# A change to a kernel

A Trainium2 kernel in raw Bass. Each change is traced through the code before it is run; then its result is given, and at the end why.

## The inputs

From the reference program:

~~~python
kernel_name = 'mk_adaln_attn_ffn_d2_seqx_r4_0ed9b6'
~~~

The reference program's inputs, by name, type and shape:

~~~text
x: float32 [4, 512, 512]
fside_BxSxS_0: float32 [4, 512, 512]
cond_512: float32 [4, 128]
L0_cond_w: float32 [512]
L0_cond_u: float32 [512]
L0_attn_Wq: float32 [512, 2048]
L0_attn_Wk: float32 [512, 2048]
L0_attn_Wv: float32 [512, 2048]
L0_attn_Wg: float32 [512, 48]
L0_attn_Wo: float32 [2048, 512]
L0_cond2_w: float32 [512]
L0_cond2_u: float32 [512]
L0_ffn_router_w: float32 [8, 512]
L0_ffn_gate_w: float32 [8, 352, 512]
L0_ffn_up_w: float32 [8, 352, 512]
L0_ffn_down_w: float32 [8, 512, 352]
L1_cond_w: float32 [512]
L1_cond_u: float32 [512]
L1_attn_w_attn: float32 [512, 1536]
L1_attn_b_attn: float32 [1536]
L1_attn_w_proj: float32 [512, 512]
L1_attn_b_proj: float32 [512]
L1_cond2_w: float32 [512]
L1_cond2_u: float32 [512]
L1_ffn_W0: float32 [2048, 512]
L1_ffn_bias0: float32 [2048]
L1_ffn_W1: float32 [512, 2048]
L1_ffn_bias1: float32 [512]
~~~

## The kernel

This version passes the check below. Parts that the changes do not touch are left out, as marked.

~~~python
from contextlib import ExitStack
import numpy as np
import concourse.bass as bass
from concourse import mybir
ALU = mybir.AluOpType
ACT = mybir.ActivationFunctionType
AX = mybir.AxisListType.X
F32 = mybir.dt.float32
F16 = mybir.dt.float16
BF16 = mybir.dt.bfloat16
I32 = mybir.dt.int32
P = 128
B, T, C = 4, 512, 512
CC = C // P
TT = T // P
# ... lines 16 to 21 left out
H0, D0 = 16, 128
NBLK, BLK = 8, 64
# ... lines 24 to 26 left out
E, I = 8, 352
KI = (I + P - 1) // P
NT = B * TT
SLOT_TILES = NT + E - 1
# ... lines 31 to 73 left out
class Wkv:
    def __init__(self, k, ctx, name, tiles, slots):
        nc = k.nc
        self.k, self.tiles = k, tiles
        def sb(n, s):
            return ctx.enter_context(nc.sbuf_tensor(f"{name}_{n}", s, F32))
# ... lines 80 to 97 left out
    def act_prepare(self, act, tile, u, loads):
        act.wait_ge(self.loaded[tile], loads * 16)
        if not (isinstance(u, int) and u == 0):
            act.wait_ge(self.s["euk"], u)
        act.activation(self.ek_raw[:], self.kt[tile][:], ACT.Exp).then_inc(self.s["ek_raw"], 1)
    def act_log(self, act, u, slot, b, n, stores):
        act.wait_ge(self.s["den"], u + 1)
        if not (isinstance(stores, int) and stores == 0):
# ... lines 106 to 113 left out
    def pool_prepare(self, pool, tile, u, p=None):
        s = self.s
        if p is not None:
            pool.wait_ge(s["ek"], p + 1)
            pool.tensor_tensor(self.ekv[:], self.ek[:], self.kt[tile][:], ALU.mult).then_inc(s["ekv"], 1)
        pool.wait_ge(s["euk"], u + 1)
        pool.tensor_tensor(self.eukv[:], self.euk[:], self.kt[tile][:], ALU.mult).then_inc(s["eukv"], 1)
    def join(self, eng, u, slot, stores):
        s = self.s
        eng.wait_ge(s["back"], u * 2 + 1)
        eng.tensor_tensor(self.bwd[:, 0, :], self.bwd[:, 0, :], self.euk[:], ALU.add).then_inc(s["den"], 1)
        eng.wait_ge(s["back"], u * 2 + 2)
        eng.wait_ge(s["eukv"], u + 1)
        if not (isinstance(stores, int) and stores == 0):
            eng.wait_ge(self.stored[slot], stores * 16)
        eng.tensor_tensor(self.nl[slot][:, 0, :], self.bwd[:, 1, :], self.eukv[:], ALU.add).then_inc(s["num"], 1)
    def dve_prepare(self, dve, u, b, n, p=None):
        s = self.s
        if p is not None:
            dve.wait_ge(s["ek_raw"], p + 1)
            if not (isinstance(p, int) and p == 0):
                dve.wait_ge(s["ekv"], p)
            dve.tensor_scalar(self.ek[:], self.ek_raw[:], EXP30, TINY, ALU.min, ALU.max).then_inc(s["ek"], 1)
        if not (isinstance(u, int) and u == 0):
            dve.wait_ge(s["num"], u)
        dve.tensor_scalar(self.euk[:], self.ek_raw[:], self.constant("eu", b, n), self.constant("cap", b, n),
                          ALU.mult, ALU.min).then_inc(s["euk"], 1)
    def dve_sums(self, dve, u, b, n, p):
# ... lines 142 to 144 left out
        dve.tensor_tensor_scan(self.fwd[:, 0, :], dec, self.ek[:], 0.0, ALU.mult, ALU.add).then_inc(s["scan"], 1)
        dve.wait_ge(s["ekv"], p + 1)
        dve.tensor_tensor_scan(self.fwd[:, 1, :], dec, self.ekv[:], 0.0, ALU.mult, ALU.add).then_inc(s["scan"], 1)
        dve.wait_ge(s["scan"], u * 2 + 2)
        dve.tensor_scalar(self.tail[:], self.fwd[:, :, T - 1], self.constant("beyond", b, n), None,
                          ALU.mult).then_inc(s["tail"], 1)
        dve.wait_ge(s["tail"], u + 1)
        if not (isinstance(u, int) and u == 0):
            dve.wait_ge(s["ln"], u)
            dve.wait_ge(s["num"], u)
        for m in range(2):
            dve.tensor_tensor_scan(self.bwd[:, m, ::-1], dec, self.fwd[:, m, ::-1], self.tail[:, m:m + 1],
                                   ALU.mult, ALU.add).then_inc(s["back"], 1)
def guarded_log(dve, out, la, lsig):
    return dve.scalar_tensor_tensor(out=out, in0=la, scalar=LOG_GUARD, in1=lsig, op0=ALU.max, op1=ALU.add)
def conditioned(dve, out, num, fomd, inverse):
    return dve.scalar_tensor_tensor(out=out, in0=num, scalar=fomd, in1=inverse, op0=ALU.mult, op1=ALU.mult)
def wkv_setup(k):
# ... lines 163 to 166 left out
    with ExitStack() as tmp:
        def sb(n, s):
            return tmp.enter_context(nc.sbuf_tensor("ws_" + n, s, F32))
# ... lines 170 to 175 left out
        with nc.Block() as block:
# ... lines 177 to 192 left out
            def _(dve):
# ... lines 194 to 199 left out
                step.inc(dve.tensor_reduce(csum[:], cond[:], AX, ALU.add))
                dve.wait_ge(act_step, 4)
                step.inc(dve.tensor_scalar(halff[:], tf[:], 0.5, 0.5, ALU.mult, ALU.add))
                then(dve.tensor_scalar(factor[:], tf[:], 0.2, 0.8, ALU.mult, ALU.add))
                for i in range(B):
                    m = dve.tensor_scalar(w["decay"][:, i, :], dk[:], halff[:, i:i + 1], DECAY_MAX, ALU.mult, ALU.min)
                then(m)
                then(dve.tensor_scalar(flat(less), flat(w["decay"]), -1.0, 1.0, ALU.mult, ALU.add))
                then(dve.scalar_tensor_tensor(out=flat(w["omd"]), in0=flat(w["decay"]), scalar=1.0, in1=flat(less),
                                              op0=ALU.add, op1=ALU.mult))
                then(dve.reciprocal(flat(inv), flat(w["omd"])))
                dve.tensor_tensor(flat(w["beyond"]), flat(w["decay"]), flat(inv), ALU.mult)
                dve.tensor_tensor(w["eu"][:], inv[:], eu[:].unsqueeze(1).to_broadcast([P, B, UNITS]), ALU.mult)
                dve.tensor_scalar(flat(w["cap"]), flat(inv), EXP30, None, ALU.mult)
                then(dve.tensor_tensor(w["fomd"][:], w["omd"][:],
                                       factor[:].unsqueeze(2).to_broadcast([P, B, UNITS]), ALU.mult))
def layer0_attn(k):
    nc, d = k.nc, k.d
    G = H0 // CC
    with ExitStack() as ctx:
        def sb(n, s, dt=F32):
            return ctx.enter_context(nc.sbuf_tensor("a0_" + n, s, dt))
# ... lines 222 to 225 left out
        wg = sb("wg", [P, CC, 3 * H0])
        wg16 = sb("wg16", [P, 2, CC, 3 * H0], F16)
# ... lines 228 to 233 left out
        of = sb("of", [P, T])
# ... lines 235 to 238 left out
        qk = sb("qk", [P, 2, T])
        ksum = sb("ksum", [P, NBLK])
        v = sb("v", [P, 2, TT, D0])
        gate_raw = sb("gate_raw", [P, TT, 3 * H0])
        gate = sb("gate", [P, H0, 3, TT])
        seen = sb("seen", [P, TT])
        wmask = sb("wmask", [P, 3 * BLK])
        cmask = sb("cmask", [P, TT, NBLK])
        nmax = sb("nmax", [P, 2, TT])
        cmax = sb("cmax", [P, TT])
        sums = sb("sums", [P, 3, TT])
        rsum = sb("rsum", [P, 3, TT])
        coef = sb("coef", [P, 3, TT])
        sw = sb("sw", [P, TT, 3 * BLK])
        ewn = sb("ewn", [P, TT, 3 * BLK])
        sc = sb("sc", [P, TT, NBLK])
        sc2 = sb("sc2", [P, TT, NBLK])
        ec = sb("ec", [P, TT, NBLK])
        pc = sb("pc", [P, TT, NBLK])
        pt = sb("pt", [P, 3, 512])
        tt_ = sb("tt_", [P, 3, 512])
        ps = [ctx.enter_context(nc.psum_tensor(f"ps0_s{i}", [P, 512], F32)) for i in range(3)]
        psq = [ctx.enter_context(nc.psum_tensor(f"ps0_q{i}", [P, 512], F32)) for i in range(2)]
        psv = ctx.enter_context(nc.psum_tensor("ps0_v", [P, 512], F32))
        pso = ctx.enter_context(nc.psum_tensor("ps0_o", [P, 512], F32))
        psg = ctx.enter_context(nc.psum_tensor("ps0_g", [P, 512], F32))
        s = {n: k.sem("a0_" + n) for n in (
# ... lines 266 to 272 stand in the diff
        wkv = Wkv(k, ctx, "wkv0", 2, PER)
        wo_raw = (acc, sb("wo_raw", [P, G, C]))
        def cols(t, j, lo=0, hi=None):
            bank, c0 = score_columns(j)
            hi = P * (j + 1) if hi is None else hi
            return t[bank][:, c0 + lo:c0 + hi] if isinstance(t, list) else t[:, bank, c0 + lo:c0 + hi]
        def win(t, j):
            return cols(t, j, max(0, P * j - WIN))
        def wcols(t, j):
            lo = 0 if j else WIN
            return t[:, j, lo:] if len(t.shape) == 3 else t[:, lo:]
        def ynew(part, c, n):
            if isinstance(n, int) and n < CC:
                return y16[:, part, c, :]
            return ynext[:, part, bass.ds(c, 1), :].rearrange("p a n -> p (a n)")
        def wo_part(part, c):
            return wo16[:, part, bass.ds(c, 1)].rearrange("p a h n -> p (a h) n")
        def o_part(group, part, i):
            return o16[:, bass.ds(group, 1), part, i, :].rearrange("p a n -> p (a n)")
        def group_units(b, c):
            return (b * CC + c) * PER + CC, (b * CC + c) * 2 + CC
        def unit_of(b, c, i):
            if i == PER:
                return ((b * CC + c + 1) // CC + 1) % B, (c + 1) % CC * LAYERS
            return ((b + 1) % B, c * LAYERS) if i == 0 else (b, c * LAYERS + i)
        kept = nc.dram_tensor("wqkv0_split", [H0 + 1] + list(w16.shape[:1]) + list(w16.shape[2:]), F16)
        def pairs(b, c, i):
            return b * (H0 // 2) + c * (G // 2) + (i // 2 + 1)
# ... lines 301 to 310 left out
        with nc.Block() as block:
            @block.sync
            def _(sp):
# ... lines 314 to 323 left out
                def all_kept():
                    for i in range(2):
                        sp.wait_ge(s[f"w_kept{i}"], 16 * (H0 // 2 + 1 - i))
# ... lines 327 to 330 left out
                def move_y(b):
                    sp.wait_ge(s["vproj"], b * H0)
# ... lines 333 to 338 left out
                def zero_slots(it):
                    rows = (SLOT_TILES + 1) * P // (B * CC)
                    dst = d["slot_x"][bass.ds(it * rows, rows), :].rearrange("(p r) c -> p r c", r=2)
                    if isinstance(it, int) and it == 0:
# ... lines 343 to 349 left out
                def group(b, c, first, output_before):
                    if output_before:
                        move_y(b)
                    for i in range(G):
                        if i == 0:
                            x_chunk((b + 1) % B, c, (b + 1) * CC + c)
                        if isinstance(b, int):
                            other = (i + 1) % 2
                            sp.wait_ge(s[f"w_ready{other}"], 16 * pairs(b, c, i + 1))
                            weights((c * G + (i + 2)) % H0)
                            keep(c * G + (i + 1), other)
                        else:
                            fetch(b * H0 + c * G + (i + 2), (c * G + (i + 2)) % H0, i % 2)
# ... lines 363 to 387 left out
                for i in range(2):
                    sp.wait_ge(s[f"w_ready{i}"], 16 * (B * H0 // 2 + 1))
# ... lines 390 to 392 left out
            def _(pool):
                pool.memset(zeros[:], 0.0).then_inc(s["const"], 1)
                pool.memset(wmask[:], 0.0).then_inc(s["const"], 1)
                pool.memset(cmask[:], 0.0).then_inc(s["const"], 1)
                pool.memset(seen[:], 1.0 / BLK).then_inc(s["const"], 1)
                pool.wait_ge(s["const"], 4)
                pool.affine_select(out=wmask[:], in_=wmask[:], compare_op=ALU.is_ge, fill=NEG, base=0,
                                   pattern=[[1, 3 * BLK]], channel_multiplier=-1).then_inc(s["const"], 1)
                pool.wait_ge(s["const"], 5)
                pool.affine_select(out=wmask[:], in_=wmask[:], compare_op=ALU.is_ge, fill=NEG, base=WIN,
                                   pattern=[[-1, 3 * BLK]], channel_multiplier=1).then_inc(s["const"], 1)
                pool.affine_select(out=cmask[:], in_=cmask[:], compare_op=ALU.is_ge, fill=NEG, base=1 - BLK,
                                   pattern=[[P, TT], [-BLK, NBLK]], channel_multiplier=1).then_inc(s["const"], 1)
                pool.affine_select(out=seen[:], in_=seen[:], compare_op=ALU.is_ge, fill=0.0, base=1 - BLK,
# ... lines 407 to 410 left out
                def o_low(g, group, i):
                    pool.wait_ge(s["o_hi"], g + 1)
                    pool.tensor_tensor(o_part(group, 1, i), of[:], o_part(group, 0, i), ALU.subtract).then_inc(s["o_lo"], 1)
# ... lines 414 to 416 left out
                def rope(g, n):
                    pool.wait_ge(s["swapped"], g * 2 + n + 1)
                    pool.tensor_tensor(rb[:, n, :], rb[:, n, :], rot[:, 2 * n + 1, :],
                                       ALU.mult).then_inc(s["roped"], 1)
                    pool.wait_ge(s["cosed"], g * 2 + n + 1)
                    pool.wait_ge(s["roped"], g * 2 + n + 1)
                    pool.tensor_tensor(qk[:, n, :], ra[:, n, :], rb[:, n, :], ALU.add).then_inc(s["q_sb"], 1)
# ... lines 424 to 426 left out
                for c in range(CC):
# ... lines 428 to 430 left out
                    if c == CC - 1:
                        y_low(c, c)
                        pool.wait_ge(s["ylo"], CC)
                        pool.sem_inc(s["y_here"], 16)
# ... lines 435 to 439 left out
                def group(b, c, first, output_before):
                    u, p = group_units(b, c)
                    for i in range(G):
                        g = b * H0 + c * G + i
                        rope(g, 1)
# ... lines 445 to 458 left out
                        rope(g + 1, 0)
                        if isinstance(b, int):
                            split(g + 2, i % 2)
                rope(0, 0)
                run(pool, group, lambda: o_low(B * H0 - 1, (B * CC - 1) % 2, G - 1))
            @block.scalar
            def _(act):
# ... lines 466 to 470 left out
                def sigmoid(out, x, steps, before, done, scale=-1.0):
                    act.activation(out, x, ACT.Exp, scale=scale).then_inc(steps, 1)
                    act.wait_ge(steps, before + 1)
                    act.activation(out, out, ACT.Ln, bias=1.0).then_inc(steps, 1)
                    act.wait_ge(steps, before + 2)
                    act.activation(out, out, ACT.Exp, scale=-1.0).then_inc(done, 1)
                def y_log(n):
                    act.wait_ge(s["x_loaded"], n * 16 + 16)
                    if not (isinstance(n, int) and n == 0):
# ... lines 480 to 516 left out
                def exps(g):
                    for bank, tiles in BANK_TILES:
                        act.wait_ge(s["nmax"], g * 3 + bank + 1)
                        for j in tiles:
                            act.activation(cols(ps, j), cols(ps, j), ACT.Exp, bias=nmax[:, 0, j:j + 1],
                                           accum_out=sums[:, 1, j:j + 1]).then_inc(s["expd"], 1)
                            act.activation(wcols(ewn, j), wcols(sw, j), ACT.Exp, bias=nmax[:, 1, j:j + 1],
                                           scale=-1.0, accum_out=sums[:, 2, j:j + 1]).then_inc(s["expd"], 1)
                    act.wait_ge(s["cmp_step"], g * CMP_STEPS + 2)
                    act.activation(ec[:], sc2[:], ACT.Exp).then_inc(s["cmp_e"], 1)
                def turn(g, group, i):
                    for m in range(3):
                        act.wait_ge(s["turned"], g * 3 + m + 1)
                        w = 256 if m == 2 else 512
                        act.activation(tt_[:, m, 0:w], ps[m][:, 0:w], ACT.Copy).then_inc(s["t_sb"], 1)
                    act.wait_ge(s["pv"], g + 1)
                    act.wait_ge(s["o_lo"], g)
                    act.activation(of[:], pso[:], ACT.Copy).then_inc(s["of"], 1)
                    act.wait_ge(s["of"], g + 1)
                    act.activation(o_part(group, 0, i), of[:], ACT.Copy).then_inc(s["o_hi"], 1)
                def group(b, c, first, output_before):
                    u, p = group_units(b, c)
                    for i in range(G):
                        g = b * H0 + c * G + i
                        if first and i == 0:
                            act.wait_ge(s["gates_raw"], b + 1)
                            sigmoid(gate_raw[:], psg[:, 0:TT * 3 * H0].rearrange("p (t n) -> p t n", t=TT),
# ... lines 544 to 564 left out
                        if isinstance(b, int):
                            act.wait_ge(s[f"w_kept{i % 2}"], 16 * pairs(b, c, i))
                            split(g + 2, i % 2)
                        if i == 0:
                            y_log((b + 1) * CC + c)
                            wkv.act_load(act, 0, ((it + 1) // CC + 1) % B, (it + 1) % CC, u + 1)
                        if i == 2:
                            wkv.act_store(act, u + 1, 1, 1, b, c)
                            wkv.act_load(act, 1, (it + 1) // CC % B, (it + 1) % CC, u + 3)
                        if i == 3:
                            wkv.act_store(act, u + 2, 2, 2, b, c)
                swap(0, 0)
                run(act, group, lambda: turn(B * H0 - 1, (B * CC - 1) % 2, G - 1))
                for slot in range(1, PER):
                    act.wait_ge(wkv.stored[slot], 16 * B * CC)
                for tile, loads in enumerate((B * CC + 3, B * CC + 3)):
                    act.wait_ge(wkv.loaded[tile], loads * 16)
            @block.tensor
            def _(pe):
                PARTS = ((0, 0), (0, 1), (1, 0))
                def gates(b):
                    pe.wait_ge(s["y_here"], b * 16 + 16)
                    for t in range(TT):
                        for c in range(CC):
                            for n, (yp, wp) in enumerate(PARTS):
# ... lines 590 to 602 stand in the diff
                        for c in range(CC):
                            for m, (yp, wp) in enumerate(PARTS):
                                mm = pe.matmul(psv[:, t * D0:(t + 1) * D0], y16[:, yp, c, t * P:(t + 1) * P],
                                               w16[:, i % 2, wp, 2, c, :], start=c + m == 0, stop=c == CC - 1 and m == 2)
                    mm.then_inc(s["vproj"], 1)
                def scores(g):
                    pe.wait_ge(s["q_sb"], g * 2 + 2)
                    for bank, tiles in BANK_TILES:
                        for j in tiles:
                            pe.matmul(cols(ps, j), qk[:, 0, j * P:(j + 1) * P], qk[:, 1, 0:P * (j + 1)],
# ... lines 613 to 623 stand in the diff
                        if bank == 0:
                            pe.wait_ge(s["p"], g * TT + TT)
                        for m in tiles:
                            _, c0 = turned_columns(m)
                            for j in range(m, TT):
                                mm = pe.transpose(ps[bank][:, c0 + (j - m) * P:c0 + (j - m + 1) * P],
                                                  cols(pt, j, m * P, (m + 1) * P), k.ident[:])
                        mm.then_inc(s["turned"], 1)
                    for n, m in enumerate((0, 1, 3, 2)):
                        bank, c0 = turned_columns(m)
                        if n == 0:
                            pe.wait_ge(s["of"], g)
                        pe.wait_ge(s["t_sb"], g * 3 + bank + 1)
                        mm = pe.matmul(pso[:, m * P:], v[:, i % 2, m, :], tt_[:, bank, c0:c0 + T - m * P],
                                       start=n == 0, stop=n == TT - 1)
                    mm.then_inc(s["pv"], 1)
                def output(group, og, c, co):
                    if co == 0:
                        pe.wait_ge(s["o_lo"], group * G + G)
                    pe.wait_ge(s["acc"], group * CC + co + 1)
                    for h in range(G):
                        for m, (op, wp) in enumerate(PARTS):
                            mm = pe.matmul(psg[:], wo16[:, wp, bass.ds(c, 1), h, co * P:(co + 1) * P]
                                           .rearrange("p a n -> p (a n)"),
                                           o_part(og, op, h), start=h + m == 0, stop=h == G - 1 and m == 2)
                    mm.then_inc(s["out_ps"], 1)
                def group(b, c, first, output_before):
                    it = b * CC + c
                    og, oc = (it + 1) % 2, (c + (CC - 1)) % CC
                    for i in range(G):
                        g = b * H0 + c * G + i
                        before = output_before or not first
                        if first and i == 0:
# ... lines 657 to 663 stand in the diff
                            values(g - 1, i + G - 1)
                        scores(g)
                        if i == 0 and before:
                            if first:
# ... lines 668 to 674 stand in the diff
                pe.wait_ge(s["wg_lo"], 1)
                run(pe, group, last)
            @block.vector
            def _(dve):
                dve.sem_inc(s["acc"], 1)
                def log_sum(n, u):
                    dve.wait_ge(s["sig"], n + 1)
                    dve.wait_ge(wkv.s["ln"], u + 1)
                    guarded_log(dve, sg[:], wkv.nl[0][:, 1, :], sg[:]).then_inc(s["lsum"], 1)
                def condition(n, b, c):
                    dve.wait_ge(s["inv"], n + 1)
                    if not (isinstance(n, int) and n == 0):
                        dve.wait_ge(s["ylo"], n)
                    conditioned(dve, yf[:], wkv.nl[0][:, 0, :], wkv.constant("fomd", b, c * LAYERS),
                                sg[:]).then_inc(s["yf"], 1)
                wkv.dve_prepare(dve, 0, 0, 0, 0)
                for c in range(CC):
                    wkv.dve_sums(dve, c, 0, c * LAYERS, c)
                    wkv.join(dve, c, 0, 0)
                    wkv.dve_prepare(dve, c + 1, *((0, (c + 1) * LAYERS) if c + 1 < CC else (1, 0)), c + 1)
                    log_sum(c, c)
                    dve.wait_ge(wkv.s["num"], c + 1)
                    condition(c, 0, c)
                dve.wait_ge(s["const"], 8)
                dve.wait_ge(s["rot"], 16)
                def gates(b):
                    dve.wait_ge(s["gates_sig"], b + 1)
                    dve.tensor_copy(gate[:].rearrange("p h k t -> p t k h"),
                                    gate_raw[:].rearrange("p t (k h) -> p t k h", k=3)).then_inc(s["gates"], 1)
                    dve.wait_ge(s["gates"], b * 2 + 1)
                    dve.tensor_tensor(gate[:, :, 0, :], gate[:, :, 0, :],
# ... lines 706 to 712 stand in the diff
                    dve.tensor_reduce(ksum[:], qk[:, 1, :].rearrange("p (m n) -> p m n", n=BLK), AX,
                                      ALU.add).then_inc(s["ksum"], 1)
                def softmax(b, g, h, between):
                    c = g * CMP_STEPS
                    for bank, tiles in BANK_TILES:
                        dve.wait_ge(s["scores"], g * 3 + bank + 1)
                        for j in tiles:
                            dve.tensor_reduce(nmax[:, 0, j:j + 1], cols(ps, j), AX, ALU.max, negate=True)
# ... lines 721 to 732 stand in the diff
                                      ALU.subtract).then_inc(s["cmp_step"], 1)
                    between()
                    dve.wait_ge(s["cmp_e"], g + 1)
                    dve.tensor_reduce(sums[:, 0, :], ec[:], AX, ALU.add).then_inc(s["cmp_step"], 1)
                    dve.wait_ge(s["cmp_step"], c + 3)
                    dve.wait_ge(s["expd"], g * 2 * TT + 2 * TT)
                    dve.wait_ge(s["gates"], b * 2 + 2)
                    dve.reciprocal(rsum[:], sums[:]).then_inc(s["cmp_step"], 1)
                    dve.wait_ge(s["cmp_step"], c + 4)
                    dve.tensor_tensor(coef[:], rsum[:], gate[:, bass.ds(h, 1)].rearrange("p a k t -> p (a k) t"),
                                      ALU.mult).then_inc(s["cmp_step"], 1)
                    dve.wait_ge(s["cmp_step"], c + 5)
                    dve.tensor_tensor(pc[:], ec[:], coef[:, 0, :].unsqueeze(2).to_broadcast([P, TT, NBLK]),
                                      ALU.mult).then_inc(s["coef"], 1)
                    dve.wait_ge(s["coef"], g + 1)
                    for n, j in enumerate((3, 2, 1, 0)):
                        dve.scalar_tensor_tensor(
                            out=cols(pt, j).rearrange("p (m n) -> p m n", n=BLK),
# ... lines 751 to 756 stand in the diff
                                                 in1=win(pt, j), op0=ALU.mult, op1=ALU.add).then_inc(s["p"], 1)
                def output(group, co, loads):
                    dve.wait_ge(s["out_ps"], group * CC + co + 1)
                    dve.wait_ge(s["acc_loaded"], loads * 16)
                    dve.scalar_tensor_tensor(out=acc[:, co, :], in0=psg[:], scalar=1.0 / WSCALE, in1=acc[:, co, :],
                                             op0=ALU.mult, op1=ALU.add).then_inc(s["acc"], 1)
                def group(b, c, first, output_before):
                    u, p = group_units(b, c)
                    bn, it = (b + 1) % B, b * CC + c
                    for i in range(G):
# ... lines 767 to 773 stand in the diff
                            condition((b + 1) * CC + c, bn, c)
                            wkv.dve_sums(dve, u + 1, b, c * LAYERS + 1, p + 1)
                        if i == 2:
                            wkv.dve_sums(dve, u + 2, b, c * LAYERS + 2, p + 1)
                        def between():
                            if i == 0 and (output_before or not first):
                                output(it - 1, 0, b * CC if first else b * CC + CC)
                            if i == 0:
                                wkv.dve_prepare(dve, u + 1, *unit_of(b, c, 1), p + 1)
                            if i == 1:
                                wkv.dve_prepare(dve, u + 2, *unit_of(b, c, 2))
                            if i == 3:
                                wkv.dve_prepare(dve, u + 3, *unit_of(b, c, PER), p + 2)
                            rope(g + 1, 0)
                        if i and (output_before or not first):
                            output(it - 1, i, b * CC if first else b * CC + CC)
                        sum_keys(g)
                        softmax(b, g, c * G + i, between)
# ... lines 792 to 797 stand in the diff
        self.gate_up = ctx.enter_context(k.nc.sbuf_tensor("gate_up", [P, E, 2, CC, I], F32))
        self.down = ctx.enter_context(k.nc.sbuf_tensor("down", [P, E, KI, C], F32))
        self.loaded = [k.sem(f"expert_loaded{e}") for e in range(E)]
def moe_and_attention(k):
    with ExitStack() as ctx:
        w = ExpertWeights(k, ctx)
        moe_route(k, w)
        moe_experts(k, w)
    with ExitStack() as ctx:
        w = Layer1Weights(k, ctx)
        moe_combine(k, w)
        layer1_attn(k, w)
def moe_route(k, w):
    nc, d = k.nc, k.d
    with ExitStack() as ctx:
        def sb(n, s, dt=F32):
            return ctx.enter_context(nc.sbuf_tensor("mr_" + n, s, dt))
        wr = sb("wr", [P, CC, E])
        xt = sb("xt", [P, CC, T])
        nl = sb("nl", [P, CC, 2, T])
        yt = sb("yt", [P, CC, T])
        rows = sb("rows", [P, NT, C])
# ... lines 820 to 838 left out
        before, past, over = after_loads(768, NT + 1, E), after_loads(1024, SLOT_TILES, E), after_loads(1280, E, NT)
# ... lines 840 to 845 left out
        with nc.Block() as block:
# ... lines 847 to 898 left out
            def _(pe):
# ... lines 900 to 916 left out
                pe.matmul(pss[:, 0:NT * E], ones[:], before[:, 0:NT, :].rearrange("p t e -> p (t e)"),
                          start=False, stop=True)
                pe.matmul(pss[:, NT * E:NT * E + E], ones[:], before[:, NT, :], start=True,
                          stop=True).then_inc(s["sums"], 1)
            @block.vector
            def _(dve):
# ... lines 923 to 945 left out
                then(dve.tensor_tensor(pick, pick, first[:].unsqueeze(1).to_broadcast([P, NT, E]), ALU.mult))
                then(dve.tensor_reduce(best[:], pick, AX, ALU.max))
                then(dve.memset(before[:, 0, :], 0.0))
                then(dve.tensor_tensor(onehot, wide(best[:]), first[:].unsqueeze(1).to_broadcast([P, NT, E]),
                                       ALU.is_equal))
                for i in range(NT):
                    then(dve.tensor_tensor(before[:, i + 1, :], before[:, i, :], onehot[:, i, :], ALU.add))
                dve.wait_ge(s["exp"], 1)
                then(dve.tensor_scalar(diff[:], diff[:], 1.0, None, ALU.add))
# ... lines 955 to 958 left out
                then(dve.tensor_reduce(tiles[:], over, AX, ALU.add))
                then(dve.tensor_tensor_scan(ends[:], ones[:, 0:E], tiles[:], 0.0, ALU.mult, ALU.add))
                then(dve.tensor_tensor(base[:], ends[:], tiles[:], ALU.subtract))
                then(dve.tensor_scalar(base[:], base[:], float(P), None, ALU.mult))
                then(dve.tensor_tensor(place, pss[:, 0:NT * E].rearrange("p (t e) -> p t e", t=NT),
                                       base[:].unsqueeze(1).to_broadcast([P, NT, E]), ALU.add))
                then(dve.tensor_tensor(place, place, onehot, ALU.mult))
                then(dve.tensor_reduce(slotf[:], place, AX, ALU.add))
# ... lines 967 to 969 left out
                then(dve.tensor_reduce(expertf[:], past, AX, ALU.add))
                then(dve.tensor_scalar(expertf[:], expertf[:], float(E - 1), None, ALU.min))
                then(dve.tensor_copy(k.tile_expert[:], expertf[:]))
def moe_experts(k, w):
    nc, d = k.nc, k.d
    with ExitStack() as ctx:
        def sb(n, s, dt=F32):
            return ctx.enter_context(nc.sbuf_tensor("me_" + n, s, dt))
# ... lines 978 to 992 left out
        with nc.Block() as block:
# ... lines 994 to 1014 left out
            def _(pool):
                for e in range(E):
                    pool.wait_ge(w.loaded[e], 32)
                    pool.sem_inc(s["experts"], 1)
            @block.tensor
            def _(pe):
                pe.wait_ge(s["a_pad"], 1)
                def turn_x(j, i, first):
                    pe.wait_ge(s[f"x{i}"], (j // 2 if isinstance(j, int) else (j - i) // 2) * 16 + 16)
# ... lines 1024 to 1028 left out
                def gate_up(j, i):
# ... lines 1030 to 1032 left out
                    for n, ps in enumerate((psg, psu)):
                        for c in range(CC):
                            mm = pe.matmul(ps[:, 0:I], xT[:, i, c * P:(c + 1) * P],
# ... lines 1036 to 1085 left out
            def _(dve):
                for i in range(2):
                    dve.sem_inc(s[f"stored{i}"], 16)
                dve.memset(a[:], 0.0).then_inc(s["a_pad"], 1)
                dve.wait_ge(s["a_pad"], 1)
                def mul(j, i):
                    dve.wait_ge(s["silu"], j + 1)
                    dve.tensor_tensor(a[:, i, 0:I], sg[:], psu[:, 0:I], ALU.mult).then_inc(s["a"], 1)
# ... lines 1094 to 1110 left out
def moe_combine(k, w):
    nc, d = k.nc, k.d
    with ExitStack() as ctx:
        def sb(n, s, dt=F32):
            return ctx.enter_context(nc.sbuf_tensor("mc_" + n, s, dt))
# ... lines 1116 to 1118 left out
        ps = [ctx.enter_context(nc.psum_tensor(f"psc_{i}", [P, 512], F32)) for i in range(2)]
        s = {n: k.sem("mc_" + n) for n in ("x0", "x1", "weighted", "turned", "x2", "stored")}
        gathered = [k.sem(f"mc_gathered{b}") for b in range(B)]
        with nc.Block() as block:
# ... lines 1123 to 1145 left out
            def _(pe):
                for i in range(NT):
# ... lines 1148 to 1150 left out
                    for c in range(CC):
                        mm = pe.transpose(ps[i % 2][:, c * P:(c + 1) * P], yw[:, i % 2, c * P:(c + 1) * P], k.ident[:])
                    mm.then_inc(s["turned"], 1)
            @block.vector
            def _(dve):
                def weigh(i):
                    dve.wait_ge(gathered[i // TT], 16 * TT)
                    if i >= 2:
                        dve.wait_ge(s["turned"], i - 1)
                    dve.tensor_scalar(yw[:, i % 2, :], got[:, i, :], k.weight[:, i:i + 1], None,
                                      ALU.mult).then_inc(s["weighted"], 1)
                weigh(0)
                for i in range(NT):
# ... lines 1164 to 1168 left out
                    dve.wait_ge(s["turned"], i + 1)
                    x = xt[:, b % 2, :, t * P:(t + 1) * P]
                    dve.tensor_tensor(x, ps[i % 2][:].rearrange("p (c n) -> p c n", c=CC), x, ALU.add).then_inc(s["x2"], 1)
class Layer1Weights:
    def __init__(self, k, ctx):
        def sb(n, s, dt=F32):
            return ctx.enter_context(k.nc.sbuf_tensor("w1_" + n, s, dt))
# ... lines 1176 to 1209 left out
def layer1_attn(k, w):
    nc, d = k.nc, k.d
    with ExitStack() as ctx:
        def sb(n, s, dt=F32):
            return ctx.enter_context(nc.sbuf_tensor("a1_" + n, s, dt))
# ... lines 1215 to 1234 left out
        nmax = sb("nmax", [P, 2, TT])
# ... lines 1236 to 1242 left out
        ps = [[ctx.enter_context(nc.psum_tensor(f"ps1_{a}{i}", [P, 512], F32)) for i in range(3)] for a in range(2)]
        pso = ctx.enter_context(nc.psum_tensor("ps1_o", [P, 512], F32))
        psp = ctx.enter_context(nc.psum_tensor("ps1_p", [P, 512], F32))
        s = {n: k.sem("a1_" + n) for n in (
            "fixed", "biased", "first_x", "first_nl", "x_loaded", "sig_step", "sig", "lsum", "inv", "yf", "yhi", "ylo", "y_here",
            "bq", "qproj", "q", "kproj", "k", "qk_low", "parts_out", "stacked", "vproj", "vf", "vhi", "vlo", "scores", "nmax", "expd",
            "turned", "thi", "tlo", "pv", "rsum", "o", "ot_ps", "ot_hi", "ot_lo", "proj", "x3", "x3_loaded", "x3_stored")}
# ... lines 1250 to 1254 left out
        def cols(t, j, lo=0, hi=None):
            bank, c0 = score_columns(j)
            hi = P * (j + 1) if hi is None else hi
            return t[bank][:, c0 + lo:c0 + hi] if isinstance(t, list) else t[:, bank, c0 + lo:c0 + hi]
        def chunk_after(b, q, n):
            return (b + (q + n) // CC) % B, (q + n) % CC
        def y_of(n):
            return y16 if isinstance(n, int) and n < CC else ynext
        with nc.Block() as block:
            @block.sync
            def _(sp):
                def xg(b, c, n):
                    x = d["x2"][bass.ds(b, 1), c].rearrange("a p n -> (a p) n")
                    nl = d["numlog"][2, bass.ds(b, 1), c].rearrange("a p m n -> (a p) m n")
                    if not (isinstance(n, int) and n == CC):
# ... lines 1270 to 1272 left out
                def residual(b):
                    x = d["x2"][bass.ds(b, 1)].rearrange("a c p n -> p (a c) n")
                    if not isinstance(b, int):
# ... lines 1276 to 1319 left out
            def _(pool):
# ... lines 1321 to 1335 left out
                pool.sem_inc(s["y_here"], 16)
# ... lines 1337 to 1353 left out
            def _(act):
                def y_log(n, side):
                    if isinstance(n, int) and n < CC:
# ... lines 1357 to 1370 left out
                def take_q(n, q):
                    act.wait_ge(s["qproj"], n + 1)
# ... lines 1373 to 1386 left out
                def exps(h, i):
                    for bank, tiles in BANK_TILES:
                        act.wait_ge(s["nmax"], h * 3 + bank + 1)
                        for j in tiles:
                            act.activation(cols(ef[:, i % 2], j), cols(ps[i % 2], j), ACT.Exp,
                                           bias=nmax[:, i % 2, j:j + 1],
                                           accum_out=sums[:, i % 2, j:j + 1]).then_inc(s["expd"], 1)
                def turned_high(h, i):
                    for bank, width in ((0, 512), (1, 512), (2, 256)):
                        act.wait_ge(s["turned"], h * 3 + bank + 1)
                        act.activation(t16[:, i % 2, 0, bank, 0:width], ps[i % 2][bank][:, 0:width],
# ... lines 1398 to 1445 left out
            def _(pe):
                def project_qk(n, q, kind):
# ... lines 1448 to 1451 left out
                    mm.then_inc(s["kproj" if kind else "qproj"], 1)
# ... lines 1453 to 1460 left out
                def scores(h, q, i):
                    a, b = ((qkf[0:D1, 0], qkf[0:D1, 1]) if i == 0 else
                            (stacks[0:SROWS, q % 2, 0, i], stacks[0:SROWS, q % 2, 1, i]))
                    for bank, tiles in BANK_TILES:
                        for j in tiles:
                            pe.matmul(cols(ps[i % 2], j), a[:, j * P:(j + 1) * P], b[:, 0:P * (j + 1)],
                                      start=True, stop=False)
                            mm = pe.matmul(cols(ps[i % 2], j, P * j), k.ident_b[:], k.causal_b[:],
                                           start=False, stop=True)
                        mm.then_inc(s["scores"], 1)
                def turn(h, i):
                    pe.wait_ge(s["expd"], h * TT + TT)
                    for bank, tiles in ((0, (0,)), (1, (1, 3)), (2, (2,))):
                        for m in tiles:
                            _, c0 = turned_columns(m)
                            for j in range(m, TT):
                                mm = pe.transpose(ps[i % 2][bank][:, c0 + (j - m) * P:c0 + (j - m + 1) * P],
                                                  cols(ef[:, i % 2], j, m * P, (m + 1) * P), k.ident[:])
                        mm.then_inc(s["turned"], 1)
                def values(h, q, i):
                    if not (isinstance(h, int) and h == 0):
                        pe.wait_ge(s["o"], h)
                    for j in range(TT):
                        for m in range(j + 1):
                            bank, c0 = turned_columns(m)
                            for n, (tp, vp) in enumerate(PARTS):
                                mm = pe.matmul(pso[:, j * D1:(j + 1) * D1],
                                               t16[:, i % 2, tp, bank, c0 + (j - m) * P:c0 + (j - m + 1) * P],
                                               v16[:, q % 2, vp, m, i * D1:(i + 1) * D1],
                                               start=m + n == 0, stop=m == j and n == 2)
                    mm.then_inc(s["pv"], 1)
# ... lines 1492 to 1573 left out
            def _(dve):
                def numlog(n):
                    return nl0[:, n] if isinstance(n, int) and n < CC else nlc[:]
                def log_sum(n, side):
                    dve.wait_ge(s["sig"], n + 1)
                    if isinstance(n, int) and n < CC:
                        dve.wait_ge(s["first_nl"], 16)
                    guarded_log(dve, sg[:, side, :], numlog(n)[:, 1, :], sg[:, side, :]).then_inc(s["lsum"], 1)
                def condition(n, side, b, c):
                    dve.wait_ge(s["inv"], n + 1)
                    if not (isinstance(n, int) and n == 0):
# ... lines 1585 to 1588 left out
                def take_v(n, q):
                    dve.wait_ge(s["vproj"], n + 1)
                    if not (isinstance(n, int) and n == 0):
                        dve.wait_ge(s["vlo"], n)
                    dve.scalar_tensor_tensor(out=vf[:], in0=psp[:].rearrange("p (t n) -> p t n", t=TT),
                                             scalar=1.0 / WSCALE,
                                             in1=bv[:, q * P:(q + 1) * P].unsqueeze(1).to_broadcast([P, TT, P]),
                                             op0=ALU.mult, op1=ALU.add).then_inc(s["vf"], 1)
                def maxima(h, i):
                    for bank, tiles in BANK_TILES:
                        dve.wait_ge(s["scores"], h * 3 + bank + 1)
                        for j in tiles:
                            m = dve.tensor_reduce(nmax[:, i % 2, j:j + 1], cols(ps[i % 2], j), AX, ALU.max, negate=True)
                        m.then_inc(s["nmax"], 1)
                def turned_low(h, i):
                    for bank, width in ((0, 512), (1, 512), (2, 256)):
                        dve.wait_ge(s["thi"], h * 3 + bank + 1)
                        dve.tensor_tensor(t16[:, i % 2, 1, bank, 0:width], ps[i % 2][bank][:, 0:width],
                                          t16[:, i % 2, 0, bank, 0:width], ALU.subtract).then_inc(s["tlo"], 1)
                    if not isinstance(h, int) or h >= 2:
                        dve.wait_ge(s["o"], h - 1)
                    dve.reciprocal(rsum[:, i % 2, :], sums[:, i % 2, :]).then_inc(s["rsum"], 1)
                def out(h, q, i):
                    dve.wait_ge(s["pv"], h + 1)
                    dve.wait_ge(s["rsum"], h + 1)
                    dve.tensor_tensor(ob[:, q % 2, :, i * D1:(i + 1) * D1],
                                      pso[:, 0:P].rearrange("p (t n) -> p t n", t=TT),
                                      rsum[:, i % 2, :].unsqueeze(2).to_broadcast([P, TT, D1]),
                                      ALU.mult).then_inc(s["o"], 1)
# ... lines 1618 to 1620 left out
                def output(b, co):
# ... lines 1622 to 1624 left out
                    dve.scalar_tensor_tensor(out=x3[:, co, :], in0=psp[:], scalar=1.0 / WSCALE,
                                             in1=x3[:, co, :], op0=ALU.mult, op1=ALU.add).then_inc(s["x3"], 1)
                def add_bias(b, first):
                    dve.wait_ge(s["x3_loaded"], b * 16 + 16)
                    for co in range(first, first + 2):
                        i = dve.tensor_scalar(x3[:, co, :], x3[:, co, :], bp[:, co:co + 1], None, ALU.add)
# ... lines 1631 to 1638 left out
                dve.tensor_scalar(bq[:], bqk[:, 0, :], SCALE, None, ALU.mult).then_inc(s["bq"], 1)
# ... lines 1640 to 1680 left out
def layer1_ffn(k):
    nc, d = k.nc, k.d
    with ExitStack() as ctx:
        def sb(n, s, dt=F32):
            return ctx.enter_context(nc.sbuf_tensor("f_" + n, s, dt))
# ... lines 1686 to 1711 left out
        with nc.Block() as block:
            @block.sync
            def _(sp):
# ... lines 1715 to 1719 left out
                def load(b, n):
# ... lines 1721 to 1723 left out
                    if not isinstance(n, int):
                        sp.wait_ge(s["xo"], n * CC - CC)
                    sp.dma_start(dst, xsrc).then_inc(s["x_loaded"], 16)
                    if not isinstance(n, int) or n:
# ... lines 1728 to 1748 left out
            def _(act):
# ... lines 1750 to 1769 left out
                def outputs(b):
                    for co in range(CC):
                        act.wait_ge(s["e_ps"], b * CC + co + 1)
                        if co >= 2 or not isinstance(b, int) or b:
# ... lines 1774 to 1828 left out
            def _(dve):
                def low(i):
                    dve.wait_ge(s["hi"], i + 1)
                    dve.scalar_tensor_tensor(out=split_piece(i, 1), in0=raw_piece(i), scalar=WSCALE,
                                             in1=split_piece(i, 0), op0=ALU.mult,
                                             op1=ALU.subtract).then_inc(s["lo"], 1)
                def condition(b, first):
# ... lines 1836 to 1840 left out
                    for c in range(CC):
                        dve.wait_ge(s["inv"], b * CC + c + 1)
                        fomd = k.wkv["fomd"][:, b:b + 1, c * LAYERS + 3] if isinstance(b, int) else \
                            k.wkv["fomd"][:, bass.ds(b, 1), c * LAYERS + 3]
                        conditioned(dve, y[:, c, :], nl[:, c, 0, :], fomd, yf[:, c, :]).then_inc(s["y"], 1)
                def outputs(b):
                    src = batch_x(b)
                    for co in range(CC):
                        dve.wait_ge(s["e16"], b * CC + co + 1)
                        dve.wait_ge(s[f"stored{co % 2}"], b * 32 + 16 * (co // 2) + 16)
                        dve.tensor_tensor(xo[:, co % 2, :], src[:, co, :], e16[:, co % 2, :],
                                          ALU.add).then_inc(s["xo"], 1)
                for i in range(2):
                    dve.sem_inc(s[f"stored{i}"], 16)
# ... lines 1855 to 1877 left out
def layouts(i):
# ... lines 1879 to 1883 left out
    wqkv = np.stack([a["L0_attn_W" + x].reshape(CC, P, H0, D0) for x in "qkv"])
# ... lines 1885 to 1887 left out
    return {
# ... lines 1889 to 1893 left out
        "wo": np.ascontiguousarray(a["L0_attn_Wo"].reshape(H0, D0, C).transpose(1, 0, 2)),
# ... lines 1895 to 1933 left out
~~~

## The check

Each version is built for the chip and then run in the instruction-level simulator with its race detector on. The run must end, and the outputs must be finite and agree with the reference within bounds. A version can fail by a data race, a semaphore race, a deadlock, NaN or inf, wrong values, a read of memory that it has not written, or a refusal by the build. The simulator fills memory that was never written with NaN and refuses most reads of bytes that still belong to an earlier tile.

## Change 1, to the kernel above

~~~diff
--- before.py
+++ after.py
@@ -266,7 +266,7 @@
             "const", "wraw", "w64", "whi", "w_ready0", "w_ready1", "w_kept0", "w_kept1", "rot", "wg_loaded", "wg64", "wg_hi", "wg_lo",
             "x_loaded", "sig_step", "sig", "lsum", "inv", "yf", "yhi", "ylo", "y_here", "gates_raw", "gates_step",
             "gates_sig", "gates", "qproj", "cosed", "swapped", "roped", "q_sb", "ksum", "vproj", "v_sb", "scores",
-            "nmax", "expd", "cmp_step", "cmp_e", "coef", "p_step", "p", "turned", "t_sb", "pv", "of", "o_hi", "o_lo",
+            "cmp_ps", "nmax", "sc", "expd", "cmp_step", "cmp_e", "coef", "p_step", "p", "turned", "t_sb", "pv", "of", "o_hi", "o_lo",
             "wo_raw0", "wo_raw1", "wo64", "wo_hi", "wo_lo", "out_ps", "acc", "acc_loaded", "x1_stored", "zeroed")}
         CMP_STEPS = 5
         PER = 3
@@ -590,13 +590,21 @@
                                 mm = pe.matmul(psg[:, t * 48:t * 48 + 48], y16[:, yp, c, t * P:(t + 1) * P],
                                                wg16[:, wp, c, :], start=c + n == 0, stop=c == CC - 1 and n == 2)
                     mm.then_inc(s["gates_raw"], 1)
-                def project(g, i, ready):
+                def cmp_scores(g):
+                    pe.wait_ge(s["ksum"], g + 1)
+                    for j in range(TT):
+                        mm = pe.matmul(ps[2][:, 256 + j * NBLK:256 + (j + 1) * NBLK],
+                                       qk[:, 0, j * P:(j + 1) * P], ksum[:], start=True, stop=True)
+                    mm.then_inc(s["cmp_ps"], 1)
+                def project(g, i, ready, scored):
                     pe.wait_ge(s[f"w_ready{i % 2}"], ready)
                     for n in range(2):
                         for c in range(CC):
                             for m, (yp, wp) in enumerate(PARTS):
                                 mm = pe.matmul(psq[n][:], w16[:, i % 2, wp, n, c, :], y16[:, yp, c, :],
                                                start=c + m == 0, stop=c == CC - 1 and m == 2)
+                            if scored and n == 0 and c == 1:
+                                cmp_scores(g - 1)
                         mm.then_inc(s["qproj"], 1)
                     pe.wait_ge(s["v_sb"], g)
                     for t in range(TT):
@@ -613,11 +621,6 @@
                                       start=True, stop=False)
                             mm = pe.matmul(cols(ps, j, P * j), k.ident_b[:], k.causal_b[:],
                                            start=False, stop=True)
-                        if bank == 2:
-                            pe.wait_ge(s["ksum"], g + 1)
-                            for j in range(TT):
-                                mm = pe.matmul(ps[2][:, 256 + j * NBLK:256 + (j + 1) * NBLK],
-                                               qk[:, 0, j * P:(j + 1) * P], ksum[:], start=True, stop=True)
                         mm.then_inc(s["scores"], 1)
                 def values(g, i):
                     for bank, tiles in ((0, (0,)), (1, (1, 3)), (2, (2,))):
@@ -657,7 +660,7 @@
                             if output_before:
                                 pe.wait_ge(s["acc"], (it - 1) * CC + 1)
                             gates(b)
-                        project(g, i, 16 * pairs(b, c, i))
+                        project(g, i, 16 * pairs(b, c, i), i or before)
                         if i and before:
                             output(it - 1, og, oc, i)
                         if i or before:
@@ -668,7 +671,8 @@
                                 pe.wait_ge(s["gates_sig"], b + 1)
                             output(it - 1, og, oc, 0)
                 def last():
-                    pe.sem_inc(s["qproj"], 1)
+                    cmp_scores(B * H0 - 1)
+                    pe.sem_inc(s["qproj"], 2)
                     values(B * H0 - 1, G - 1)
                     for co in range(CC):
                         output(B * CC - 1, (B * CC - 1) % 2, CC - 1, co)
@@ -706,7 +710,7 @@
                                       seen[:].unsqueeze(1).to_broadcast([P, H0, TT]), ALU.mult).then_inc(s["gates"], 1)
                 def rope(g, n):
                     dve.wait_ge(s["qproj"], g * 2 + n + 1)
-                    dve.wait_ge(s["q_sb"], g * 2 + n)
+                    dve.wait_ge(s["q_sb"], g * 2)
                     dve.tensor_tensor(ra[:, n, :], psq[n][:], rot[:, 2 * n, :], ALU.mult).then_inc(s["cosed"], 1)
                 def sum_keys(g):
                     dve.wait_ge(s["q_sb"], g * 2 + 2)
@@ -721,12 +725,12 @@
                             i = dve.tensor_tensor_reduce(out=wcols(sw, j), in0=win(ps, j), in1=wcols(wmask, j),
                                                          scale=-1.0, scalar=3.0e38, op0=ALU.add, op1=ALU.min,
                                                          accum_out=nmax[:, 1, j:j + 1])
-                        if bank == 2:
-                            i = dve.scalar_tensor_tensor(
-                                out=sc[:], in0=ps[2][:, 256:256 + TT * NBLK].rearrange("p (t m) -> p t m", t=TT),
-                                scalar=1.0 / BLK, in1=cmask[:], op0=ALU.mult, op1=ALU.add)
                         i.then_inc(s["nmax"], 1)
-                    dve.wait_ge(s["nmax"], g * 3 + 3)
+                    dve.wait_ge(s["cmp_ps"], g + 1)
+                    dve.scalar_tensor_tensor(
+                        out=sc[:], in0=ps[2][:, 256:256 + TT * NBLK].rearrange("p (t m) -> p t m", t=TT),
+                        scalar=1.0 / BLK, in1=cmask[:], op0=ALU.mult, op1=ALU.add).then_inc(s["sc"], 1)
+                    dve.wait_ge(s["sc"], g + 1)
                     dve.tensor_reduce(cmax[:], sc[:], AX, ALU.max).then_inc(s["cmp_step"], 1)
                     dve.wait_ge(s["cmp_step"], c + 1)
                     dve.tensor_tensor(sc2[:], sc[:], cmax[:].unsqueeze(2).to_broadcast([P, TT, NBLK]),
@@ -751,6 +755,7 @@
                             in0=cols(ps, j).rearrange("p (m n) -> p m n", n=BLK), scalar=coef[:, 1, j:j + 1],
                             in1=pc[:, j, 0:2 * (j + 1)].unsqueeze(2).to_broadcast([P, 2 * (j + 1), BLK]),
                             op0=ALU.mult, op1=ALU.add).then_inc(s["p_step"], 1)
+                    rope(g + 1, 1)
                     for n, j in enumerate((3, 2, 1, 0)):
                         dve.wait_ge(s["p_step"], g * TT + n + 1)
                         dve.scalar_tensor_tensor(out=win(pt, j), in0=wcols(ewn, j), scalar=coef[:, 2, j:j + 1],
@@ -767,7 +772,6 @@
                         g = b * H0 + c * G + i
                         if first and i == 0:
                             gates(b)
-                        rope(g, 1)
                         if i == 0:
                             wkv.dve_sums(dve, u, bn, c * LAYERS, p)
                         if i == 1:
@@ -792,6 +796,7 @@
                         if i == 0:
                             log_sum((b + 1) * CC + c, u)
                 rope(0, 0)
+                rope(0, 1)
                 run(dve, group, lambda: [output(B * CC - 1, co, B * CC) for co in range(CC)])
 class ExpertWeights:
     def __init__(self, k, ctx):
~~~

### Trace

**Step 1. The hunks in order.**
- Semaphore list: adds `cmp_ps` and `sc`.
- PE: new `cmp_scores(g)` waits `ksum` and writes `ps[2][:, 256 + ...]`. `project` gains `scored` and calls `cmp_scores(g - 1)` inside the `psq[0]` chain after c == 1.
- PE `scores`: the compressed matmuls leave bank 2, and with them the `ksum` wait.
- PE `group`: passes `i or before`.
- PE `last`: calls `cmp_scores(B * H0 - 1)`, and `sem_inc(s["qproj"], 2)` replaces 1.
- DVE `rope`: the wait becomes `q_sb >= g * 2` for both n.
- DVE `softmax`: the `sc` read of `ps[2][:, 256:]` moves after all `nmax` increments. It waits `cmp_ps` and increments `sc`. The wait `nmax >= g*3+3` is gone.
- DVE: `rope(g + 1, 1)` sits after the `p_step` loop, the call at the head of `group` is gone, and `rope(0, 1)` is added before `run`.

**Step 2. Counts of `cmp_ps` and the first and last trips.** For b=0, c=0, i=0, `before` is False, so `project(0, ...)` issues nothing. `project(1, ...)` has i=1 and issues `cmp_scores(0)`, so `cmp_ps` becomes 1, which DVE awaits as `g + 1` with g=0. At c=1, i=0, g=4, `not first` makes `before` true and `cmp_scores(3)` runs. At the end B*H0 is 64; `project(63)` issues 62 and `last` issues 63, giving 64. Every head is scored once.

**Step 3. `qproj` at the end.** Is `rope(64, 1)` satisfied? It waits `qproj >= 130`. Projects 0 to 63 give 128, and `last` adds 2. `q_sb >= 128` holds after head 63. It is met.

**Step 4. The relaxed `q_sb` wait.** `rope(g+1, 1)` overwrites `ra[:, 1]`, last read by Pool's add for (g, 1), whose increment makes `q_sb` 2g+2. The wait is `(g+1)*2` = 2g+2, which is exact. `ra[:, 0]` was read before that, and Pool's wait `cosed >= g*2+n+1` counts in the order (g,0), (g,1), (g+1,0), (g+1,1), which the new DVE order keeps.

**Step 5. Operands of `cmp_scores(g)`.** It reads `qk[:, 0]` and `ksum` later than before. Can Pool overwrite `qk[:, 0]` first? Pool's `rope(g+1, 0)` add waits `cosed >= 2g+3`, hence DVE's `rope(g+1, 0)`, hence `qproj >= 2g+3`. That increment is on the last matmul of `psq[0]`, issued after `cmp_scores(g)`. The Trainium skill's TensorE page says matmuls complete in program order, so the reads are done. `ksum` is rewritten by `sum_keys(g+1)`, which waits `q_sb >= 2g+4`, later still. For the accumulation bits, `start=True` on `ps[2]` clears only that bank; the interrupted `psq[0]` group is in another tensor of a full bank, and its sum survives.

**Step 6. Deadlock.** DVE in `softmax(g)` now waits for part of `project(g+1)` before `cmp_step` and `between`. What must PE pass between `scores(g)` and there? At i == 0 there may be `output(it-1, ..., 0)`, needing `o_lo` from ACT's `turn(g-1)`. `values(g-1)` ahead of `scores(g)` needs that same function's `t_sb`, so `turn(g-1)` does not sit behind `exps(g)`. At a batch boundary PE waits `acc >= (it-1)*CC+1`; DVE's `output(..., 3)` precedes `softmax` at i=3, and `condition` ran at i=1. `ksum` comes from `sum_keys(g)` before `softmax(g)`. `rope(g+1, 1)` needs `qproj` 2g+4, issued before the `v_sb` wait. No cycle appears in the printed lines; parts of the Pool and ACT groups (445 to 458, 544 to 564) are left out.

**Step 7. Bank `ps[2]`, PE against DVE.** `ps[2]` is `[P, 512]` F32, 2048 bytes, one bank. Formerly the compressed matmuls preceded `mm.then_inc(s["scores"], 1)` for bank 2, so DVE could not touch the bank until PE had finished. Now for head 0, `scores(0)` ends with `scores` = 3. DVE then runs `tensor_reduce(nmax..., cols(ps, j))` and the `tensor_tensor_reduce` over `win(ps, j)` for bank 2's tiles. PE goes on to `project(1)`, runs six matmuls into `psq[0]`, and enters `cmp_scores(0)`.

Does anything hold PE until DVE is done with bank 2? The only wait in it is `ksum >= 1`, which `sum_keys(0)` met before `softmax(0)` began. Ahead of that call, `project` itself waits only `w_ready`. No wait by PE on `nmax` lies on this path. So PE writes columns 256 to 511 of the bank while DVE may read columns 0 to 255 of the same bank and the same partitions. The bytes differ, but the Trainium skill's PSUM page says that different addresses in one bank and quadrant still collide, and that the rule is to guard by bank. On timing, six 512-column matmuls take about 1.3 µs at the warm rate, while DVE has eight PSUM passes to make over the three banks, so an overlap is plausible.

**Step 8. Bank `ps[2]`, ACT against both.** ACT's `exps` waits `nmax >= g*3+3` for bank 2, then runs `activation(cols(ps, j), cols(ps, j), ACT.Exp, ...)` in place. That increment now comes before the `sc` read. Does the `sc` read wait for those activations? It waits only `cmp_ps >= g+1`. Do the activations wait for it? The `cmp_step >= g*5+2` wait comes after the bank loop. So the DVE read of `ps[2][:, 256:512]` and ACT's read and write of bank 2 are unordered. PE's `cmp_scores` write is equally unordered with those activations. Formerly the `sc` read carried the bank's `nmax` increment, which ordered all of this.

**Step 9. The rest.** The `sc` buffer is now ordered for `cmax` by `sc >= g+1`. The removed `nmax` wait protected only that. The repeat of `psq` writes is still behind `scores(g)`'s `q_sb >= 2g+2`. The operands are as legal as before: DVE reads one PSUM tensor and `cmask` in SBUF. `values(g)` transposes into the banks only after `p`, which follows the `sc` read.

**Step 10. Forecast.** Values and counts hold, and no cycle is visible. Three pairs of engines share bank `ps[2]` with nothing between them: PE's compressed scores against DVE's maxima, PE's against ACT's exponentials, and DVE's `sc` read against ACT's exponentials. The first arises from head 0 on. The bytes are disjoint, so a pass remains possible only if no two accesses are judged to conflict in the bank. A PSUM bank conflict is the expected first failure.

Verdict before the run: it fails with a data race (chance of passing: 21 in 100).

### Result

The version failed with a data race.

~~~text
PsumBankConflict: PSUM bank conflict (core 0): DVE READ(ps0_s2) and the earlier PE WRITE(ps0_s2) both use PSUM bank 2, partitions 0-31, and nothing orders them: the earlier instruction is PE instruction #138 and engine DVE is only synchronized with PE instructions through #128.
Prior Instruction I-2871 :  PE Matmult out=[dt.float32@ps0_s2_set+280:[[512, 128], [1, 8]]] in=[dt.float32@a0_ksum_set:[[8, 128], [1, 8]], dt.float32@a0_qk_set+384:[[1024, 128], [1, 128]]] start_tensor_calc=True stop_tensor_calc=True tile_size=(128, 128) tile_position=(0, 0)  update:S[a0_cmp_ps]++1
Current Instruction I-5735 : DVE TensorReduce wait:S[a0_scores]>=3 out=[dt.float32@a0_nmax_set+1:[[8, 128], [1, 1]]] in=[dt.float32@ps0_s2_set:[[512, 128], [1, 256]]] op=AluOpType.max axis=AxisListType.X negate=True 
~~~

## Trying a fix

Step 7 found this fault: PE's I-2871, a `cmp_scores` matmul into `ps0_s2`, against DVE's maximum I-5735. Step 8's two pairs share that bank. A repair must order all three pairs or move the compressed scores to a bank idle then; `pso` is idle once `of` reaches g, without PE waiting for `exps`.

~~~diff
--- before.py
+++ after.py
@@ -593,6 +593,7 @@
                 def cmp_scores(g):
                     pe.wait_ge(s["ksum"], g + 1)
+                    pe.wait_ge(s["of"], g)
                     for j in range(TT):
-                        mm = pe.matmul(ps[2][:, 256 + j * NBLK:256 + (j + 1) * NBLK],
+                        mm = pe.matmul(pso[:, j * NBLK:(j + 1) * NBLK],
                                        qk[:, 0, j * P:(j + 1) * P], ksum[:], start=True, stop=True)
                     mm.then_inc(s["cmp_ps"], 1)
@@ -729,5 +730,5 @@
                     dve.wait_ge(s["cmp_ps"], g + 1)
                     dve.scalar_tensor_tensor(
-                        out=sc[:], in0=ps[2][:, 256:256 + TT * NBLK].rearrange("p (t m) -> p t m", t=TT),
+                        out=sc[:], in0=pso[:, 0:TT * NBLK].rearrange("p (t m) -> p t m", t=TT),
                         scalar=1.0 / BLK, in1=cmask[:], op0=ALU.mult, op1=ALU.add).then_inc(s["sc"], 1)
                     dve.wait_ge(s["sc"], g + 1)
~~~

The new `of` wait puts the write to `pso` behind ACT's copy for head g - 1. DVE reads it before incrementing `p`, and `values(g)` waits for `p` before overwriting the bank. `turn(g - 1)` feeds `values(g - 1)`, which precedes `scores(g)`, so the wait should add no cycle. All accesses to `ps0_s2` keep their former order. The remaining risk is a left-out use of `pso`, or a deadlock from the moved `rope` that the conflict hid. Chance of passing: 84 in 100.

The patched version passed the check.

The run confirms that moving the compressed scores to `pso` behind `of >= g` clears the fault, and no deadlock appeared; the patched version was not run on a chip. It cures the fault rather than quieting the check: the compressed write and read leave `ps0_s2`. The compressed scores stay inside `project`, at the price of one PE wait on ACT's previous copy. That wait was not tested without the move.

## Why change 1 failed

The columns are disjoint, so the deciding rule is the Trainium skill's PSUM page: different engines need ordering per bank and quadrant. In the passing kernel the compressed matmuls stood before `mm.then_inc(s["scores"], 1)`, so DVE's wait on `scores` covered them.

A chip would be harmed where the accesses overlap: the page measured TensorE writes against VectorE reads at disjoint columns raising `PSUM_COLLISION`, with mostly wrong read data. This kernel on a chip is not run.

The trace in hindsight. The forecast was right, and step 7 decided it; its six matmuls and eight passes recount correctly. Its "columns 256 to 511" is false, as is step 8's `ps[2][:, 256:512]`: `TT * NBLK` is 32, so the write and the `sc` read cover columns 256 to 287; the conflict is the same.

Step 5 is false for g = 63: "That increment is on the last matmul of `psq[0]`". There it is `pe.sem_inc(s["qproj"], 2)`; the overwrite of `qk[:, 0]` is held instead by DVE's `cmp_ps` wait before `between()`.

Step 6 is false in "needing `o_lo` from ACT's `turn(g-1)`": Pool's `o_low` increments `o_lo`, after ACT's `o_hi`.

Step 2 took the value of `first` from the left-out `run`; step 6 rested partly on left-out Pool and ACT lines. The result settles step 10's doubt whether disjoint bytes still conflict. Step 8's PE and DVE races with ACT follow from the code but were not reported; the patched version has neither, using `pso`.

To carry over. When matmuls move past the increment that published their PSUM bank, check every other engine's access to that bank in the same 32-partition quadrants, disjoint columns included, for a wait that orders it against the moved write.
